# A change to a kernel

A Trainium2 kernel in Tile. Each change is traced through the code before it is run; then its result is given, and at the end why.

## The inputs

From the reference program:

~~~python
kernel_name = 'mk_hybrid_d1_jaxref_r8_52dbc0'
~~~

The reference program's inputs, by name, type and shape:

~~~text
L0_attn_a_x: float32 [4, 1024, 128]
L0_attn_a_Wq: float32 [128, 128]
L0_attn_a_Wk: float32 [128, 128]
L0_attn_a_Wv: float32 [128, 128]
L0_attn_a_Wo: float32 [128, 128]
L0_attn_b_ln_g: float32 [128]
L0_attn_b_ln_b: float32 [128]
L0_attn_b_W_in: float32 [128, 512]
L0_attn_b_conv_w: float32 [256, 4]
L0_attn_b_conv_b: float32 [256]
L0_attn_b_W_xp: float32 [256, 40]
L0_attn_b_W_dt: float32 [8, 256]
L0_attn_b_b_dt: float32 [256]
L0_attn_b_A_log: float32 [256, 16]
L0_attn_b_D_param: float32 [256]
L0_attn_b_W_out: float32 [256, 128]
L0_attn_b_res_scale: float32 [1]
L0_ffn_k0: bool [256, 512]
L0_ffn_k1: bool [512, 512]
L0_ffn_k2: bool [512, 128]
L0_ffn_s0: float32 []
L0_ffn_s1: float32 []
L0_ffn_s2: float32 []
~~~

## The kernel

This version passes the check below. Parts that the changes do not touch are left out, as marked.

~~~python
from contextlib import ExitStack, contextmanager
from itertools import chain
import concourse.bass as bass
import concourse.tile as tile
from concourse import bass_utils, mybir
from concourse._compat import with_exitstack
F32 = mybir.dt.float32
BF16 = mybir.dt.bfloat16
I32 = mybir.dt.int32
U8 = mybir.dt.uint8
F32R = mybir.dt.float32r
AF = mybir.ActivationFunctionType
ALU = mybir.AluOpType
AX = mybir.AxisListType
PSUM = bass.MemoryType.PSUM
P = 128
B, T, C = 4, 1024, 128
NP = B // 2
R = 64
NT = T // R
H, HD = 16, 8
W = 32
SCALE = HD**-0.5
NEG = -1.0e30
EPS = 1e-5
FF = 512
E, N, DC, DR = 256, 16, 4, 8
NH = E // P
CH = 512
@with_exitstack
def hybrid_kernel(ctx: ExitStack, tc: tile.TileContext, x, Wq, Wk, Wv, Wo, ln_g, ln_b, W_in, conv_w,
# ... lines 32 to 34 left out
    class InOrder:
        def __init__(self, engine):
            self.engine = engine
        def __getattr__(self, name):
            def issue(*args, **kwargs):
                ins = getattr(self.engine, name)(*args, **kwargs)
                return tc.keep_in_program_order(ins) if keep else ins
            return issue
    ve, te, sc, gp = (InOrder(e) for e in (nc.vector, nc.tensor, nc.scalar, nc.gpsimd))
    const = ctx.enter_context(tc.tile_pool(name="const", bufs=1))
    xpool = ctx.enter_context(tc.tile_pool(name="xpool", bufs=1))
    small = ctx.enter_context(tc.tile_pool(name="small", bufs=4))
    dram = ctx.enter_context(tc.tile_pool(name="dram", bufs=1, space=bass.MemoryType.DRAM))
    pools = []
    def bank(name):
        return pools[-1].tile([P, CH], F32, tag="ps", name=name)
    @contextmanager
    def banks(n):
        with tc.tile_pool(name=f"psum{len(pools)}", bufs=n, space=PSUM) as pool:
            pools.append(pool)
            yield
            pools.pop()
    xs = []
    for bp in range(NP):
        t = xpool.tile([P, NT, C], F32, tag=f"x{bp}", name=f"x{bp}")
        xs.append(t)
    def load_x(bp, cs, second):
        for c in cs:
            for b2 in range(2):
                (second if b2 else nc.sync).dma_start(
                    xs[bp][b2 * R : (b2 + 1) * R, 4 * c : 4 * c + 4, :],
                    x[2 * bp + b2].rearrange("(m r) c -> r m c", r=R)[:, 4 * c : 4 * c + 4, :],
                )
    ident = const.tile([P, P], F32, name="ident")
    prev_mask = const.tile([P, W], I32, name="prev_mask")
    own_t = const.tile([P, W], F32, name="own_t")
    prev_t = const.tile([P, W], F32, name="prev_t")
    HB = H // 2
    head_of = const.tile([P, HB], F32, name="head_of")
    k0s = const.tile([P, 2, FF], U8, name="k0s")
    k1s = const.tile([P, 4, FF], U8, name="k1s")
    k2s = const.tile([P, 4, C], U8, name="k2s")
    scal = const.tile([P, 4], F32, name="scal")
    def load_mlp():
        for t, k in ((k0s, k0), (k1s, k1), (k2s, k2)):
            nc.sync.dma_start(t, k.rearrange("(i p) f -> p i f", p=P))
        for i, s in enumerate((s0, s1, s2, res_scale)):
            nc.sync.dma_start(scal[:, i : i + 1], s.partition_broadcast(P))
    def tables(stats, scales):
        with tc.tile_pool(name="setup", bufs=1) as setup:
            row = setup.tile([P, P], I32, name="row")
            gp.iota(row, pattern=[[0, P]], base=0, channel_multiplier=1)
            col = setup.tile([P, P], I32, name="col")
# ... lines 88 to 92 left out
            eight = setup.tile([P, HB], I32, name="eight")
# ... lines 94 to 103 left out
    spread_ids = const.tile([P, 2, N], I32, name="spread_ids")
    neg = const.tile([P, 1], F32, name="neg")
    nc.gpsimd.memset(neg, NEG)
    warm = const.tile([P, 1], F32, name="warm")
    minus_half = const.tile([P, 8], F32, name="minus_half")
    nc.gpsimd.memset(minus_half, -0.5)
    one_t = const.tile([P, 1], F32, name="one_t")
    nc.gpsimd.memset(one_t, 1.0)
    among_scans = [False]
    def ln_sums(src, name, soon=False):
        n = src.shape[1]
        st = small.tile([P, n, 6], F32, tag="st", name=f"st_{name}")
        mv = small.tile([P, n, 2], F32, tag="mv", name=f"mv_{name}")
# ... lines 117 to 137 left out
    def ln_stats(src, name, soon):
        n = src.shape[1]
        mv = yield from ln_sums(src, name, soon)
        yield Piece(gp=1.7)
        rs = small.tile([P, 2, n], F32, tag="rs", name=f"rs_{name}")
        gp.tensor_scalar_add(rs[:, 0], mv[:, :, 1], EPS)
        gp.tensor_tensor(rs[:, 0], rs[:, 0], minus_half[:, :n], ALU.pow)
        gp.tensor_scalar_mul(rs[:, 1], mv[:, :, 0], -1.0)
        gp.tensor_mul(rs[:, 1], rs[:, 1], rs[:, 0])
        yield Piece()
        return rs
    def ln_apply(dst, src, scale, bias):
        for i in range(src.shape[1]):
            sc.activation(
                dst[:, i, :], src[:, i, :], AF.Identity, bias=bias[:, i : i + 1], scale=scale[:, i : i + 1]
            )
    def attention(actx):
        wp = actx.enter_context(tc.tile_pool(name="attw", bufs=1))
        ap2 = actx.enter_context(tc.tile_pool(name="att2", bufs=2))
        ap3 = actx.enter_context(tc.tile_pool(name="att3", bufs=3))
        pw = actx.enter_context(tc.tile_pool(name="attps", bufs=1, space=PSUM))
        pr = actx.enter_context(tc.tile_pool(name="attpr", bufs=5, space=PSUM))
        tiles = [(bp, m) for bp in range(NP) for m in range(NT)]
        def spare(name):
            return pr.tile([P, CH], F32, tag="pr", name=name)
        kxs = [wp.tile([P, 4, HB, P], F32, name=f"kx{i}") for i in range(2)]
        VQ = W + 4
        vbs = [wp.tile([P, 16, 4, VQ], F32, name=f"vb{i}") for i in range(2)]
        wqkv = wp.tile([P, 3, C], F32, name="wqkv")
        woT = wp.tile([P, C], F32, name="woT")
        wsrc = ap3.tile([P, 4, C], F32, name="wsrc", tag="prod")
# ... lines 169 to 174 left out
        def weights_in():
            wt = spare("wt")
            for i in range(4):
                te.transpose(wt[:, i * C : (i + 1) * C], wsrc[:, i], ident)
            sc.copy(wqkv.rearrange("p i c -> p (i c)"), wt[:, : 3 * C])
            sc.copy(woT, wt[:, 3 * C :])
        norms, sums = {}, {}
        def stats(cc, tiles_of=range(4)):
            bp, c = divmod(cc, NT // 4)
            if cc not in sums:
                sums[cc] = small.tile([P, 4, 2], F32, tag="mva", name=f"mva{cc}", bufs=2)
            mv = sums[cc]
            for i in tiles_of:
                st = small.tile([P, 6], F32, tag="sta", name=f"sta{cc}_{i}", bufs=2)
                ve.bn_stats(st, xs[bp][:, 4 * c + i, :])
                ve.bn_aggr(mv[:, i, :], st)
        def scales(cc):
            mv = sums.pop(cc)
            rs = norms[cc] = small.tile([P, 2, 4], F32, tag="rsa", name=f"rsa{cc}", bufs=2)
            gp.tensor_scalar_add(rs[:, 0], mv[:, :, 1], EPS)
            gp.tensor_tensor(rs[:, 0], rs[:, 0], minus_half[:, :4], ALU.pow)
            gp.tensor_scalar_mul(rs[:, 1], mv[:, :, 0], -1.0)
            gp.tensor_mul(rs[:, 1], rs[:, 1], rs[:, 0])
# ... lines 198 to 203 left out
        kv = [ap2.tile([P, NT, 2 * C], F32, name=f"kv{bp}", tag="kv") for bp in range(NP)]
        vS = [ap2.tile([P, C, NT], F32, name=f"vS{bp}", tag="vS") for bp in range(NP)]
        prep = {}
        def prep_steps(cc):
            bp, c = divmod(cc, NT // 4)
            yield
            xn = ap2.tile([P, 4, C], F32, name=f"xn{cc}", tag="xn")
# ... lines 211 to 221 left out
            xnT = ap2.tile([P, CH], F32, name=f"xnT{cc}", tag="xnT")
# ... lines 223 to 227 left out
            def project(i):
                pn = spare(f"pn{cc}_{i}")
                te.matmul(
                    pn[:, : 3 * C], xnT[:, i * P : (i + 1) * P], wqkv.rearrange("p i c -> p (i c)"),
                    start=True, stop=True,
                )
                return pn
            qs = ap2.tile([P, 4, C], F32, name=f"qs{cc}", tag="qs")
            def keep_rows(i, pn):
                m = 4 * c + i
                sc.copy(qs[:, i], pn[:, :C])
                sc.copy(kv[bp][:, m], pn[:, C : 3 * C])
                sc.copy(vS[bp][:, :, m], pn[:, 2 * C : 3 * C])
            yield
            kx = kxs[cc % 2]
            qT = ap2.tile([P, CH], F32, name=f"qT{cc}", tag="qT")
# ... lines 244 to 250 left out
            else:
                kT = ap2.tile([P, CH], F32, name=f"kT{cc}", tag="kT")
# ... lines 253 to 267 left out
            vd = dram.tile([4, P, C], F32, name=f"vd{cc}")
            nc.sync.dma_start(vd.rearrange("t p c -> p t c"), kv[bp][:, 4 * c : 4 * c + 4, C:])
            vr = ap2.tile([P, 16, C], F32, name=f"vr{cc}", tag="vr")
# ... lines 271 to 276 left out
        def scores(i):
# ... lines 278 to 281 left out
            ps = psum["s", i] = pw.tile([P, H, 2, W], F32, name=f"ps{i}", tag="ps")
# ... lines 283 to 298 left out
            S[i] = ap2.tile([P, H, W + NT - 1], F32, name=f"S{i}", tag="S")
        def keep_scores(i):
            sc.copy(S[i][:, :, :W], psum["s", i][:, :, 0, :])
        def product(i):
            bp, m = tiles[i]
            if m:
                prods[i] = ap3.tile([P, NT - 1, C], F32, name=f"prod{i}", tag="prod")
                gp.tensor_tensor(
                    prods[i][:, :m], kv[bp][:, :m, :C],
                    prep[i // 4][2][:, i % 4 : i % 4 + 1, :].to_broadcast([P, m, C]), ALU.mult,
                )
# ... lines 310 to 323 left out
        def softmax_scores(i):
            bp, m = tiles[i]
            n = W + m
            s = S[i]
            if m:
                ve.tensor_reduce(
                    s[:, :, W:n].rearrange("p h m -> p m h"),
                    prods.pop(i)[:, :m].rearrange("p m (h d) -> p m h d", h=H), AX.X, ALU.add,
                )
            mx = pw.tile([P, H], F32, name=f"mx{i}", tag="mx")
            ve.tensor_reduce(mx, s[:, :, :n], AX.X, ALU.max)
            ve.tensor_tensor(s[:, :, :n], s[:, :, :n], mx.unsqueeze(2).to_broadcast([P, H, n]), ALU.subtract)
        def softmax_exp(i):
            m = tiles[i][1]
            e = ap3.tile([P, H * (W + NT - 1)], F32, name=f"E{i}", tag="E")
            E[i] = e[:, : H * W], e[:, H * W : H * (W + m)].rearrange("p (h m) -> p h m", h=H)
            s = S.pop(i)
            sc.activation(
                E[i][0].rearrange("p (h k) -> p h k", h=H), s[:, :, :W], AF.Exp, scale=SCALE
            )
            if m:
                sc.activation(E[i][1], s[:, :, W : W + m], AF.Exp, scale=SCALE)
        def strided_products(i):
            bp, m = tiles[i]
            if m:
                prodv[i] = ap3.tile([P, C, NT - 1], F32, name=f"prodv{i}", tag="prod")
                gp.tensor_tensor(
                    prodv[i][:, :, :m].rearrange("p (h d) m -> p h d m", h=H),
                    vS[bp][:, :, :m].rearrange("p (h d) m -> p h d m", h=H),
                    E[i][1].unsqueeze(2).to_broadcast([P, H, HD, m]), ALU.mult,
                )
        def strided(i):
            bp, m = tiles[i]
            sums_of = outs[i] = ap2.tile([P, 4, VQ], F32, name=f"or{i}", tag="or")
            if not m:
                gp.memset(sums_of, 0.0)
            else:
                ve.tensor_reduce(
                    sums_of[:, :, :W], prodv.pop(i)[:, :, :m].rearrange("p (j c) m -> p j c m", j=4), AX.X, ALU.add
                )
                ve.tensor_reduce(
                    sums_of[:, :, W:], E[i][1].rearrange("p (j a) m -> p j a m", j=4), AX.X, ALU.add
                )
        def weights(i):
            e = E[i][0]
            pt = psum["t", i] = spare(f"pt{i}")
            for j in range(4):
                te.transpose(pt[:, j * P : (j + 1) * P], e[:, j * P : (j + 1) * P], ident)
        def weights_own(i):
            eo = ap2.tile([P, 16, W], F32, name=f"eo{i}", tag="eo")
            pt3 = psum["t", i].rearrange("p (a q) -> p a q", q=W)
            ve.tensor_tensor(eo, pt3, own_t.unsqueeze(1).to_broadcast([P, 16, W]), ALU.mult)
            ep = ap2.tile([P, 16, W], F32, name=f"ep{i}", tag="ep")
            ew[i] = eo, ep
        def weights_all(i):
            sc.copy(ew[i][1].rearrange("p a q -> p (a q)"), psum.pop(("t", i)))
        def weights_before(i):
            eo, ep = ew[i]
            gp.tensor_sub(ep, ep, eo)
        def spread_values(cc, heads):
            vr = prep[cc][3]
            for a in heads:
                rows = slice(a * W, (a + 1) * W)
                src = vr[rows].rearrange("k g (j a d) -> k (g j) a d", j=4, d=HD)
                dst = vbs[cc % 2][rows].rearrange("k g j c -> k (g j) c")[:, :, :W]
                dst = dst.rearrange("k j (a d) -> k j a d", d=HD)
                sc.copy(dst[:, :, a], src[:, :, a])
        def values(i):
            bp, m = tiles[i]
            eo, ep = (t.rearrange("p (j g) q -> p j g q", g=4) for t in ew.pop(i))
            def value(g, j):
                k, g = divmod(4 * i + g, 16)
                return vbs[k % 2][:, g, j]
            pa = spare(f"pa{i}")[:, : 4 * VQ]
            psum["a", i] = pa.rearrange("p (j c) -> p j c", j=4)
            te.matmul(
                pa, ident, outs.pop(i).rearrange("p j c -> p (j c)"), start=True, stop=False, skip_group_check=True
            )
            for j in range(4):
# ... lines 403 to 414 left out
        def divide(i):
            pa = psum.pop(("a", i))
            rden = small.tile([P, 4, 4], F32, name=f"rden{i}", tag="rden", bufs=2)
            ve.reciprocal(rden, pa[:, :, W:])
            o = outs[i] = ap2.tile([P, C], F32, name=f"o{i}", tag="o")
            ve.tensor_tensor(
                o.rearrange("p (j a d) -> p j a d", j=4, a=4),
                pa[:, :, :W].rearrange("p j (a d) -> p j a d", a=4),
                rden.unsqueeze(3).to_broadcast([P, 4, 4, HD]), ALU.mult,
            )
        def turn_out(i):
            psum["o", i] = spare(f"po{i}")
            te.transpose(psum["o", i][:, :P], outs.pop(i), ident)
        def keep_out(i):
            outs[i] = ap2.tile([P, P], F32, name=f"oT{i}", tag="oT")
            sc.copy(outs[i], psum.pop(("o", i))[:, :P])
        def project_out(i):
            psum["y", i] = spare(f"py{i}")
            te.matmul(psum["y", i][:, :C], outs.pop(i), woT, start=True, stop=True)
        def residual(i):
            bp, m = tiles[i]
            ve.tensor_add(xs[bp][:, m, :], xs[bp][:, m, :], psum.pop(("y", i))[:, :C])
        LEAD = 7
        starts = {(3 if cc == 1 else 4 * cc) - LEAD: cc for cc in range(len(tiles) // 4)}
        preps = []
        last = len(tiles)
        for i in range(-LEAD, last + 5):
            def at(k, stage):
                if 0 <= i + k < last:
                    stage(i + k)
# ... lines 445 to 469 left out
            for p in preps:
                next(p, None)
            at(-4, turn_out)
            at(-3, values)
            at(-4, keep_out)
            for p in preps:
                next(p, None)
            cc, step = divmod(i + LEAD, 4)
            if cc + 2 < last // 4:
                stats(cc + 2, range(step, step + 1))
                if step == 3:
                    scales(cc + 2)
# ... lines 482 to 488 left out
    class Piece:
        def __init__(self, banks=0, evict=False, same=False, ready=None, urgent=False, lump=False, loose=False, **us):
            self.banks, self.us, self.evict, self.same, self.ready = banks, us, evict, same, ready
            self.loose = loose
            self.urgent, self.lump = urgent, lump
        def hurries(self):
            return self.urgent() if callable(self.urgent) else self.urgent
    def fill(us, banks=1, ready=None, **more):
        return Piece(banks, pe=us, ready=ready, **more)
    def more(us):
        return Piece(pe=us, same=True)
    def urgent(**us):
        return Piece(urgent=True, **us)
    def evict(lump=False, **us):
        return Piece(evict=True, lump=lump, **us)
    class Work:
        def __init__(self, pieces):
            self.pieces = pieces
            self.held = 0
            self.since = 0.0
            self.count = 0
            self.next = next(pieces, None)
        def run(self):
            self.held = self.next.banks + (0 if self.next.evict else self.held)
            self.count += 1
            self.next = next(self.pieces, None)
        def may(self):
            return self.next is not None and (self.next.ready is None or self.next.ready())
    def weave(*works):
        while any(w.next for w in works):
            for w in works:
                if w.may():
                    w.run()
    fw = ctx.enter_context(tc.tile_pool(name="ffnw", bufs=1))
    fx = ctx.enter_context(tc.tile_pool(name="ffnx", bufs=2))
    with tc.tile_pool(name="kload", bufs=1) as kl:
        sign = fw.tile([P, 2], F32, name="sign")
        below = fw.tile([P, 2], F32, name="below")
# ... lines 527 to 529 left out
        total = fw.tile([P, 1], F32, name="total")
# ... lines 531 to 534 left out
        twice = fw.tile([P, 2], F32, name="twice")
        ve.tensor_scalar_mul(twice, sign, 2.0)
        w0 = fw.tile([P, FF], F32R, name="w0")
        diff = kl.tile([P, FF], F32, name="diff")
        ve.tensor_sub(diff, k0s[:, 0], k0s[:, 1])
        ve.tensor_scalar_mul(w0, diff, twice[:, 0:1])
        w1 = fw.tile([P, 4, FF], F32R, name="w1")
        ve.tensor_scalar(w1, k1s, twice[:, 1:2], sign[:, 1:2], ALU.mult, ALU.subtract)
        w2 = fw.tile([P, 4, C], F32R, name="w2")
        ve.tensor_scalar(w2, k2s, 2.0, -1.0, ALU.mult, ALU.add)
    waste = fw.tile([P, C], F32, name="waste")
    fed = set()
    CT = NT // 4
    HALF = CT // 2
    h1_free = [True]
    def mlp(u, tiles, split, pool, lane, own=None, soon=False, hasty=False, stats=None):
        nt = tiles.shape[1]
        cols = nt * C
        parts = 2 if split else 1
        kind = F32R if split else F32
        def wt(w):
            return w if split else w.bitcast(F32)
        def empty(dsts, srcs, relu):
            n = len(srcs)
            yield Piece(n if split else 0, evict=True, sc=0.57 * n, same=soon or hasty)
            for dst, bk in zip(dsts, srcs):
                if relu:
                    sc.activation(dst[:, 0], bk, AF.Relu)
                else:
                    sc.copy(dst[:, 0], bk)
            if split:
                yield evict(ve=0.68 * n)
                for dst, bk in zip(dsts, srcs):
# ... lines 568 to 570 left out
                    else:
                        ve.tensor_sub(dst[:, 1], bk, high)
        if stats is None:
            stats = yield from ln_stats(tiles, f"f{u}", soon)
        yield Piece(sc=1.6)
        xn = fx.tile([P, nt, C], F32, name=f"fxn{u}", tag=f"fxn{lane}", bufs=1)
        ln_apply(xn, tiles, stats[:, 0], stats[:, 1])
        yield fill(0.8)
        tp = bank(f"ftp{u}")[:, :cols]
        for i in range(nt):
            te.transpose(tp[:, i * P : (i + 1) * P], xn[:, i, :], ident)
        xnT = pool.tile([P, 2, cols], kind, name=f"fxnT{u}", tag=f"fxnT{lane}")
        yield from empty([xnT], [tp], False)
        for f0 in (0, 2):
            yield fill(1.1 if split else 1.8, 2, ready=(lambda: own or h1_free[0]) if f0 == 0 else None, loose=f0 == 2)
            if f0 == 0:
                if own:
                    h1 = own(u)
                else:
                    h1 = pool.tile([P, 4, 2, cols], kind, name=f"h1{u}", tag="h1")
                    h1 = [h1[:, f] for f in range(4)]
                    h1_free[0] = False
                h2 = pool.tile([P, 4, cols], F32, name=f"h2{u}", tag=f"h2{lane}")
            pf = [bank(f"pf{u}_{f0 + f}")[:, :cols] for f in range(2)]
            for f in range(2):
                w = wt(w0[:, (f0 + f) * P : (f0 + f + 1) * P])
                for s in range(parts):
                    te.matmul(pf[f], w, xnT[:, s], start=s == 0, stop=s == parts - 1)
            yield from empty(h1[f0 : f0 + 2], pf, True)
        for f0 in (0, 2):
            yield fill(2.05 if split else 1.8, 2, loose=f0 == 2)
            pg = [bank(f"pg{u}_{f0 + f}")[:, :cols] for f in range(2)]
            for f in range(2):
                for i in range(4):
                    if (i == 0 and f) or (i == 2 and not split):
                        yield more(2.05 if split else 1.8)
                    w = wt(w1[:, i, (f0 + f) * P : (f0 + f + 1) * P])
                    for s in range(parts):
                        te.matmul(pg[f], w, h1[i][:, s], start=i + s == 0, stop=i == 3 and s == parts - 1)
            yield evict(sc=1.2)
            for f in range(2):
                sc.activation(h2[:, f0 + f], pg[f], AF.Relu)
        if not own:
            h1_free[0] = True
        for i in range(nt):
            if i == 0:
                yield fill(2.0)
                po = bank(f"pfo{u}")[:, :cols]
            elif i == 2:
                yield more(2.0)
            for f in range(4):
                te.matmul(
                    po[:, i * C : (i + 1) * C], h2[:, f, i * P : (i + 1) * P], w2[:, f].bitcast(F32),
                    start=f == 0, stop=f == 3,
                )
        yield evict(ve=0.7)
        xc = tiles.rearrange("p m c -> p (m c)")
        ve.scalar_tensor_tensor(xc, po, total, xc, ALU.mult, ALU.add)
    def early(bp, c, *args):
        yield from mlp(f"a{bp}_{c}", xs[bp][:, 4 * c : 4 * c + 4, :], True, *args, hasty=bp == 1 and c < HALF)
        fed.add(("a", bp, c))
    def late(bp, c, *args):
        f = c // HALF
        yield Piece(ready=lambda: all(("o", b, f) in fed for b in (2 * bp, 2 * bp + 1)), same=True)
        tiles = xs[bp][:, 4 * c : 4 * c + 4, :]
        yield from mlp(f"b{bp}_{c}", tiles, True, *args)
        for b2 in range(2):
            nc.sync.dma_start(
                out[2 * bp + b2].rearrange("(m r) c -> r m c", r=R)[:, 4 * c : 4 * c + 4, :],
                tiles[b2 * R : (b2 + 1) * R],
            )
    def late_batch(b, groups, *args):
        yield Piece(ready=lambda: ("o", b, 1) in fed, same=True)
        g = slice(groups[0], groups[-1] + 1)
        tiles = own_x[b][:, g]
        stats = own_stats[b][:, :, g] if b in own_stats else None
        yield from mlp(f"c{b}_{groups[0]}", tiles, True, *args, soon=True, stats=stats)
        nc.sync.dma_start(out[b, T // 2 :].rearrange("(g p) c -> p g c", p=P)[:, g], tiles)
    mw = ctx.enter_context(tc.tile_pool(name="mamw", bufs=1))
    mn = ctx.enter_context(tc.tile_pool(name="mamn", bufs=2))
    f1 = ctx.enter_context(tc.tile_pool(name="ffn1", bufs=1))
    def vec(name, src, n):
        t = mw.tile([P, n], F32, name=name)
        nc.gpsimd.dma_start(t, src.rearrange("(h p) -> p h", p=P))
        return t
    g_t, b_t = vec("ln_g", ln_g, 1), vec("ln_b", ln_b, 1)
    cb_t, bdt_t, dp_t = vec("cb", conv_b, NH), vec("bdt", b_dt, NH), vec("dp", D_param, NH)
    w_in = mw.tile([P, 2 * E], F32, name="w_in")
    nc.sync.dma_start(w_in, W_in)
    w_xp = mw.tile([P, NH, 6 * N + DR], F32, name="w_xp")
    xp = W_xp.rearrange("(h p) r -> p h r", p=P)
    for i in range(3):
        nc.gpsimd.dma_start(w_xp[:, :, 2 * N * i : 2 * N * (i + 1)], xp[:, :, DR:])
    nc.gpsimd.dma_start(w_xp[:, :, 6 * N :], xp[:, :, :DR])
    w_dt = mw.tile([6 * N + DR, E], F32, name="w_dt")
    nc.gpsimd.dma_start(w_dt[6 * N :, :], W_dt)
    a_t = mw.tile([P, NH, N], F32, name="a_t")
# ... lines 668 to 670 left out
    w_out = mw.tile([P, NH, C], F32, name="w_out")
    nc.sync.dma_start(w_out, W_out.rearrange("(h p) c -> p h c", p=P))
    gp.tensor_scalar_mul(w_out, w_out, scal[:, 3:4])
    w_conv = mw.tile([P, DC, E], F32, name="w_conv")
    with tc.tile_pool(name="cload", bufs=1) as cl:
        taps = cl.tile([P, E, DC], F32, name="taps")
        nc.sync.dma_start(taps, conv_w.partition_broadcast(P))
        ve.tensor_mul(
            w_conv, w_in[:, :E].unsqueeze(1).to_broadcast([P, DC, E]), taps.rearrange("p e k -> p k e")
        )
    skip_d = mw.tile([P, NH, P], F32, name="skip_d")
    for h in range(NH):
        gp.tensor_scalar_mul(skip_d[:, h], ident, dp_t[:, h : h + 1])
    carry = [mw.tile([P, NH, N], F32, name=f"carry{b2}") for b2 in range(2)]
    spread = mw.tile([P, N, P], BF16, name="spread")
    minus_i = mw.tile([4 * N, 4 * N], BF16, name="minus_i")
    ve.tensor_scalar_mul(minus_i, ident[: 4 * N, : 4 * N], -1.0)
    parts_in_order = [(b, f) for bp in range(NP) for f in range(2) for b in (2 * bp, 2 * bp + 1)]
    order_of = {k: i for i, k in enumerate(parts_in_order)}
    units = [(b, f, n) for b, f in parts_in_order for n in range(N)]
    PER = N
    mamba_in, mamba_pre, prepared = {}, {}, set()
    now = [0]
    def mamba_norm(bp, c):
        u = f"{bp}_{c}"
        f = c // HALF
        tiles = xs[bp][:, 4 * c : 4 * c + 4, :]
        before = order_of[2 * bp, f] - 4
        yield Piece(
            same=True, ready=lambda: ("a", bp, c) in fed and (before < 0 or (*parts_in_order[before + 1], 0) in prepared)
        )
        mv = yield from ln_sums(tiles, f"z{u}", soon=bp == 0)
        yield Piece(gp=2.7)
        rs = small.tile([P, 5, 4], F32, tag="rs2", name=f"rs_z{u}", bufs=2)
        gp.tensor_scalar_add(rs[:, 0], mv[:, :, 1], EPS)
        gp.tensor_scalar(rs[:, 1], mv[:, :, 1], 1.0 + EPS, EPS * EPS, ALU.mult, ALU.add)
        both = rs[:, 0:2].rearrange("p a n -> p (a n)")
        gp.tensor_tensor(both, both, minus_half, ALU.pow)
        gp.tensor_scalar_mul(rs[:, 4], mv[:, :, 0], -1.0)
        gp.tensor_mul(rs[:, 2:4], rs[:, 0:2], rs[:, 4:5].to_broadcast([P, 2, 4]))
        gp.tensor_scalar_add(rs[:, 0], rs[:, 0], 1.0)
        yield Piece()
        yield Piece(sc=1.6)
        xn = fx.tile([P, 4, C], F32, name=f"mxn{u}", tag="mxn", bufs=1)
        ln_apply(xn, tiles, rs[:, 1], rs[:, 3])
        if c % HALF == 0:
            to = mamba_in[bp, f] = mn.tile([P, 2, DC - 1 + CH], F32, name=f"mxnT{bp}_{f}", tag="mxnT")
            if f:
                gp.tensor_copy(to[:, :, : DC - 1], mamba_in[bp, 0][:, :, CH:])
            else:
                gp.memset(to[:, :, : DC - 1], 0.0)
        yield fill(0.8)
        tp = bank(f"mtp{u}")
        for i in range(4):
            te.transpose(tp[:, i * P : (i + 1) * P], xn[:, i, :], ident)
        yield Piece(sc=1.6, same=True)
        ln_apply(tiles, tiles, rs[:, 0], rs[:, 2])
        yield evict(sc=0.6)
        t0 = DC - 1 + c % HALF * 4 * R
        sc.activation(
            mamba_in[bp, f][:, :, t0 : t0 + 4 * R].rearrange("p b (m r) -> p m b r", r=R),
            tp.rearrange("p (m b r) -> p m b r", b=2, r=R), AF.Identity, bias=b_t, scale=g_t,
        )
        fed.add(("n", bp, c))
    def gate_of(v, gate, xnT):
        yield fill(1.8, 2, loose=True)
        pz = [bank(f"pz{v}_{h}") for h in range(NH)]
        for h in range(NH):
            te.matmul(pz[h], w_in[:, E + h * P : E + (h + 1) * P], xnT[:, DC - 1 :], start=True, stop=True)
        yield evict(lump=True, sc=3.8)
        for h in range(NH):
            sc.activation(gate[:, h], pz[h], AF.Silu)
    def mamba_pre_half(b, f):
        bp, b2, place = b // 2, b % 2, order_of[b, f]
        yield Piece(
            ready=lambda: all(("n", bp, c) in fed for c in range(f * HALF, (f + 1) * HALF))
            and (place < 4 or ("o", *parts_in_order[place - 4]) in fed),
            same=True,
        )
        v = f"{b}_{f}"
        xnT = mamba_in[bp, f][:, b2, :]
        gate = m2.tile([P, NH, CH], F32, name=f"gate{v}", tag="gate", bufs=4)
        if place:
            yield from gate_of(v, gate, xnT)
        yield Piece(same=True, ready=lambda: place < 3 or now[0] >= (place - 2) * PER + 3)
        def late():
            return now[0] >= (place - 1) * PER - 1
        def hurry():
            return now[0] >= place * PER - 8
        def urgent(**us):
            return Piece(urgent=hurry, **us)
        u2 = m2.tile([P, NH, CH], F32, name=f"u2{v}", tag="u2", bufs=3)
        for h in range(NH):
            for k in range(DC):
                if h + k == 0:
                    yield fill(1.8, 2, urgent=hurry, loose=True)
                    pc = [bank(f"pc{v}_{h}") for h in range(NH)]
                elif k % 2 == 0:
                    yield Piece(pe=1.8, urgent=hurry)
# ... lines 770 to 772 left out
        yield evict(lump=True, sc=3.9)
        for h in range(NH):
            sc.activation(u2[:, h], pc[h], AF.Silu, bias=cb_t[:, h : h + 1])
        yield Piece(same=True, ready=lambda: place < 2 or late())
        dt = m2.tile([P, NH, CH], F32, name=f"dt{v}", tag="dt")
        du = m2.tile([P, NH, CH], F32, name=f"du{v}", tag="du")
        bc = m2.tile([6 * N, CH], BF16, name=f"bc{v}", tag="bc")
        bd = dram.tile([N, CH], F32, name=f"bd{v}")
        dtl = m1.tile([6 * N + DR, CH], F32, name=f"dtl{v}", tag="dtl")
        mamba_pre[b, f] = gate, u2, dt, du, bc, bd
        yield urgent()
        yield fill(1.8, urgent=hurry)
        px = bank(f"px{v}")
        for h in range(NH):
            te.matmul(px[: 6 * N + DR], w_xp[:, h], u2[:, h], start=h == 0, stop=h == NH - 1)
        res = dtl
        w = m1.tile([N, CH], F32, name=f"w{v}", tag="w")
# ... lines 790 to 794 left out
        else:
            yield Piece(1, evict=True, sc=1.8)
            sc.copy(bc, px[: 6 * N])
        sc.copy(dtl[6 * N :], px[6 * N : 6 * N + DR])
        sc.copy(w, px[:N])
        nc.sync.dma_start(bd, w)
        prepared.add((b, f, "b"))
        if not place:
            sc.copy(bc[: 4 * N], res[: 4 * N])
        else:
            for rows in (4 * N, 2 * N):
                yield urgent(pe=0.5)
                te.matmul(
                    px[:rows], minus_i[:rows, :rows], bc[:rows], start=False, stop=True, skip_group_check=True
                )
                yield Piece(1 if rows == 4 * N else 0, evict=True, sc=0.6)
                sc.copy(bc[:rows], px[:rows])
        yield fill(1.8, 2, urgent=hurry)
        pd = [bank(f"pd{v}_{h}") for h in range(NH)]
        for h in range(NH):
            te.matmul(pd[h], w_dt[6 * N :, h * P : (h + 1) * P], dtl[6 * N :], start=True, stop=True)
        yield evict(lump=True, sc=3.9)
        for h in range(NH):
            sc.activation(dt[:, h], pd[h], AF.Softplus, bias=bdt_t[:, h : h + 1])
        if not place:
            ve.tensor_sub(res[: 2 * N], res[: 2 * N], bc[: 2 * N])
        yield urgent(sc=0 if place else 0.6)
        if not place:
            sc.copy(bc[: 2 * N], res[: 2 * N])
        for h in range(NH):
            yield urgent(gp=1.3)
            gp.tensor_mul(du[:, h], dt[:, h], u2[:, h])
            prepared.add((b, f, h))
        if not place:
            yield from gate_of(v, gate, xnT)
    def mamba_out(bp, f):
        pair = [(2 * bp + b2, f) for b2 in range(2)]
        yield Piece(ready=lambda: all(("g", *k) in fed for k in pair), same=True)
        for q in range(HALF):
            yield fill(2.0)
            po = bank(f"pmo{bp}_{f}{q}")
            for b2 in range(2):
                if b2:
                    yield more(2.0)
                gate = mamba_pre[pair[b2]][0]
                for i in range(4):
                    t0 = (4 * q + i) * R
                    for h in range(NH):
                        te.matmul(
                            po[b2 * R : (b2 + 1) * R, i * C : (i + 1) * C], gate[:, h, t0 : t0 + R], w_out[:, h],
                            start=h == 0, stop=h == NH - 1,
                        )
            yield evict(ve=0.7)
            c = f * HALF + q
            xc = xs[bp][:, 4 * c : 4 * c + 4, :].rearrange("p m c -> p (m c)")
            ve.tensor_add(xc, xc, po)
        fed.update(("o", *k) for k in pair)
    own_x, own_stats = {}, {}
    def mamba_out_own(b):
        yield Piece(ready=lambda: ("g", b, 1) in fed, same=True)
        gate = mamba_pre[b, 1][0]
        rows = slice((b % 2) * R, (b % 2 + 1) * R)
        final = b == B - 1
        own_x[b] = fx.tile([P, 4, C], F32, name=f"ox{b}", tag="ox_last" if final else "mxn", bufs=1)
        yield fill(2.1)
        po = bank(f"pmo{b}_own")
        for g in range(4):
            if g == 2:
                yield more(2.1)
            cols = slice(g * C, (g + 1) * C)
            for h in range(NH):
                te.matmul(
                    po[:, cols], gate[:, h, g * P : (g + 1) * P], w_out[:, h], start=h == 0, stop=False,
                    skip_group_check=True,
                )
            for k in range(2):
                te.matmul(
                    po[k * R : (k + 1) * R, cols], ident[rows, rows], xs[b // 2][rows, NT // 2 + 2 * g + k, :],
                    start=False, stop=True, skip_group_check=True,
                )
        yield evict(sc=0.6)
        if final:
            st = small.tile([P, 4, 6], F32, tag="st", name="st_last")
            mv = small.tile([P, 4, 2], F32, tag="mv", name="mv_last")
            for g in range(4):
                ve.bn_stats(st[:, g], po[:, g * C : (g + 1) * C])
            for g in range(4):
                ve.bn_aggr(mv[:, g], st[:, g])
            rs = own_stats[b] = small.tile([P, 2, 4], F32, tag="rs", name="rs_last")
            gp.tensor_scalar_add(rs[:, 0], mv[:, :, 1], EPS)
            gp.tensor_tensor(rs[:, 0], rs[:, 0], minus_half[:, :4], ALU.pow)
            ve.scalar_tensor_tensor(rs[:, 1], mv[:, :, 0], -1.0, rs[:, 0], ALU.mult, ALU.mult)
        sc.copy(own_x[b].rearrange("p g c -> p (g c)"), po)
        fed.add(("o", b, 1))
    def scans(wide, ready):
        bss, dbs, das, hss = {}, {}, {}, {}
        py = {}
        last = len(units) - 1
        def load_b(i):
            if i <= last and i % 2 == 0:
                b, f, n = units[i]
                ready(b, f, "b")
                bss[i] = m2.tile([P, 2, CH], F32, name=f"bs{i}", tag="bs", bufs=2)
                nc.sync.dma_start(bss[i], mamba_pre[b, f][5][n : n + 2, :].partition_broadcast(P))
        def drive(i):
            if i <= last:
                b, f, n = units[i]
                ready(b, f, NH - 1)
                dbs[i] = m2.tile([P, NH, CH], F32, name=f"db{i}", tag="db", bufs=3)
                bs = bss[i - n % 2][:, n % 2]
                gp.tensor_tensor(dbs[i], mamba_pre[b, f][3], bs.unsqueeze(1).to_broadcast([P, NH, CH]), ALU.mult)
        def decay(i, h):
            if i <= last:
                b, f, n = units[i]
                das[i, h] = wide.tile([P, CH], F32, name=f"da{i}_{h}", tag="da", bufs=2)
                sc.activation(das[i, h], mamba_pre[b, f][2][:, h], AF.Exp, scale=a_t[:, h, n : n + 1])
        def fold(i):
            h = i % 2
            k = i - 2 - h
            if 0 <= k <= last:
                gp.tensor_add(hss[k + 1][:, h], hss[k + 1][:, h], hss[k][:, h])
        def total(i):
            h = 1 - i % 2
            k = i - 3 - h
            if not 0 <= k <= last:
                return
            b, f, n = units[k]
            if n == 0:
                py[b, f, h] = wide.tile([P, CH], F32, name=f"pys{b}_{f}{h}", tag=f"pys{h}")
                te.matmul(py[b, f, h], skip_d[:, h], mamba_pre[b, f][1][:, h], start=True, stop=False)
            te.matmul(py[b, f, h], ident, hss[k + 1][:, h], start=False, stop=n == N - 2)
        def gated(i):
            h = i % 2
            k = i - 4 - h
            if not 0 <= k <= last:
                return False
            b, f, n = units[k]
            if n == N - 2:
                gate = mamba_pre[b, f][0]
                ve.tensor_mul(gate[:, h], gate[:, h], py.pop((b, f, h)))
                if h == NH - 1:
                    fed.add(("g", b, f))
            return n == N - 2
        done = {}
        def after(*keys):
            return [done.get(k, 0.0) for k in keys]
# ... lines 941 to 948 left out
        for i, (b, f, n) in enumerate(units):
# ... lines 950 to 956 left out
            pc = wide.tile([P, CH], F32, name=f"pcc{i}", tag="pcc")
            te.matmul(pc, spread[: 6 * N, n, :], mamba_pre[b, f][4], start=True, stop=True)
            done["pcc", i] = spend("pe", 0.4, *after(("hc", i - 1)))
            hs = m2.tile([P, NH, CH], F32, name=f"hs{i}", tag="hs")
            db = dbs.pop(i)
            for h in range(NH):
                first = carry[b % 2][:, h, n : n + 1] if f else 0.0
                ve.tensor_tensor_scan(hs[:, h], das.pop((i, h)), db[:, h], first, ALU.mult, ALU.add)
                done["hs", i, h] = spend("ve", 1.235 if f else 1.175, *after(("da", i, h), ("db", i)))
            decay(i + 1, 0)
# ... lines 967 to 969 left out
            if f == 0:
                sc.copy(carry[b % 2][:, :, n : n + 1], hs[:, :, CH - 1 :])
            decay(i + 1, 1)
            done["da", i + 1, 1] = spend("sc", 0.67 if f else 0.86, *after(("hs", i, 1)))
            if gated(i):
                spend("ve", 0.68, *after(("sum", i - 1)))
            hss[i] = m2.tile([P, NH, CH], F32, name=f"hc{i}", tag="hc", bufs=6)
# ... lines 977 to 986 left out
    SPARE = 3
    times = dict(pe=0.0, ve=0.0, sc=0.0, gp=0.0)
    works = []
    def spend(engine, us, *others):
        times[engine] = max(times[engine], *others, 0.0) + us
        return times[engine]
    def ends(w):
        t, found, waits = 0.0 if w.next.loose else w.since, {}, False
        for k, us in w.next.us.items():
            waits = waits or (k == "ve" and t > max(times[k], found.get(k, 0.0)) + 0.1)
            t = found[k] = max(times[k], t) + us
        return found, waits
    def issue(w):
        for k, us in w.next.us.items():
            owed[k] -= us
        found, _ = ends(w)
        times.update(found)
        if found:
            w.since = max(w.since, max(found.values()) + 0.1)
        w.run()
    RATES = {"pe": 2.9, "ve": 1.2, "sc": 2.4, "gp": 1.2}
    owed = dict.fromkeys(RATES, 0.0)
    emptied = set()
    def evictions(lumps=True, forced=False):
        emptied.clear()
        for w in works:
            while w.next is not None and w.next.evict and (lumps or not w.next.lump):
                if not forced and (ends(w)[1] or any(w.since > times[k] + 0.8 for k in w.next.us)):
                    break
                hasty = w.next.same
                issue(w)
                emptied.add(w)
                if w.held and not hasty:
                    break
    def pieces(until, lumps=True):
        forced = not until
        evictions(lumps, forced)
        for k, rate in RATES.items():
            owed[k] = min(max(owed[k], -2 * rate) + (0 if forced else rate / 2), rate / 2)
        left = SPARE - sum(w.held for w in works)
        for w in works[:-2] + sorted(works[-2:], key=lambda w: w.count):
            moved = w in emptied and now[0] < len(units) - 10
            while w.may() and not w.next.evict and w.next.banks <= left:
                if moved and not w.next.same and not (forced and w in emptied):
                    break
                if not (forced or w.next.hurries()):
                    if any(us and owed[k] <= 0 for k, us in w.next.us.items()):
                        break
                    if "pe" in w.next.us and ends(w)[0]["pe"] > until:
                        break
                left -= w.next.banks
                issue(w)
                moved = True
            if forced and moved:
                break
    def ready(*part):
        while part not in prepared:
            pieces(None)
    def stream(*kinds):
        for k in kinds:
            yield from k
    work = ExitStack()
    m1 = work.enter_context(tc.tile_pool(name="mam1", bufs=1))
    m2 = work.enter_context(tc.tile_pool(name="mam2", bufs=2))
    def in_scan_buffers(u):
        return [m2.tile([P, 2, CH], F32R, name=f"h1{u}_{f}", tag="hc", bufs=6) for f in range(4)]
    first_half = range(HALF)
    second_half = range(HALF, CT)
    lanes = [
        Work(stream(
            early(0, lane, f1, lane, *[in_scan_buffers] * lane),
            early(0, 2 + lane, f1, lane),
            early(1, lane, f1, lane),
            early(1, 2 + lane, f1, lane),
            *(late(0, 2 * q + lane, f1, lane) for q in range(CT // 2)),
            late(1, lane, f1, lane),
            *(late_batch(B - 2, range(4), f1, lane) for _ in range(lane, 1)),
        ))
        for lane in range(2)
    ]
    with banks(8):
        first = [
            Work(stream(*(mamba_norm(0, c) for c in first_half))),
            Work(mamba_pre_half(*parts_in_order[0])),
        ]
        turn = 0
        while (*parts_in_order[0], NH - 1) not in prepared:
            turn += 1
            if turn == 12:
                ve.tensor_tensor(
                    spread,
                    spread_ids[:, 0].unsqueeze(2).to_broadcast([P, N, P]),
                    spread_ids[:, 1].unsqueeze(2).to_broadcast([P, N, P]),
                    ALU.is_equal,
                )
            wanted = first[-1].may() and "pe" in first[-1].next.us
            for w in first + ([] if wanted else lanes):
                if w.may():
                    w.run()
        for w in lanes:
            while w.next.evict or w.held:
                w.run()
    with banks(SPARE), tc.tile_pool(name="wide", bufs=1, space=PSUM) as wide:
        keep.append(True)
        works.extend([
            first[-1],
            Work(stream(*(mamba_pre_half(*k) for k in parts_in_order[1:]))),
            Work(stream(*(mamba_norm(0, c) for c in second_half), *(mamba_norm(1, c) for c in range(CT)))),
            Work(stream(mamba_out(0, 0), mamba_out(0, 1), mamba_out(1, 0), mamba_out_own(B - 2))),
            *lanes,
        ])
        among_scans[0] = True
        scans(wide, ready)
        among_scans[0] = False
        works.insert(0, Work(mamba_out_own(B - 1)))
        while any(w.next for w in works):
            able = [
                w for w in works if w.may() and (w.next.evict or w.next.banks <= SPARE - sum(v.held for v in works))
            ]
            issue(min(able, key=lambda w: max(ends(w)[0].values(), default=w.since)))
        keep.clear()
    with banks(8):
        work.close()
        with tc.tile_pool(name="ffn_last", bufs=1) as pool:
            def own(u):
                return [pool.tile([P, 2, 2 * C], F32R, name=f"h1{u}_{f}", tag=f"h1{u}_{f}") for f in range(4)]
            weave(*(Work(late_batch(B - 1, range(2 * k, 2 * k + 2), pool, k, own)) for k in range(2)))
_INS = ["L0_attn_a_x", "L0_attn_a_Wq", "L0_attn_a_Wk", "L0_attn_a_Wv", "L0_attn_a_Wo",
        "L0_attn_b_ln_g", "L0_attn_b_ln_b", "L0_attn_b_W_in", "L0_attn_b_conv_w", "L0_attn_b_conv_b",
        "L0_attn_b_W_xp", "L0_attn_b_W_dt", "L0_attn_b_b_dt", "L0_attn_b_A_log", "L0_attn_b_D_param",
        "L0_attn_b_W_out", "L0_attn_b_res_scale", "L0_ffn_k0", "L0_ffn_k1", "L0_ffn_k2",
        "L0_ffn_s0", "L0_ffn_s1", "L0_ffn_s2"]
def kernel(**inputs):
    import numpy as np
    import concourse.bacc as bacc
    nc = bacc.Bacc("TRN2", target_bir_lowering=False, num_devices=1)
    arrays, args = {}, []
    for name in _INS:
        a = np.ascontiguousarray(inputs[name])
        if a.ndim == 0:
            a = a.reshape(1)
        arrays[f"in_{name}_dram"] = a
        args.append(nc.dram_tensor(f"in_{name}_dram", a.shape, mybir.dt.from_np(a.dtype), kind="ExternalInput").ap())
    args.append(nc.dram_tensor("out_0_dram", (B, T, C), F32, kind="ExternalOutput").ap())
    with tile.TileContext(nc) as tc:
        hybrid_kernel(tc, *args)
    r = bass_utils.run_bass_kernel_spmd(nc, [arrays], core_ids=[0])
    return r.results[0]["out_0_dram"]
~~~

## The check

Each version is built for the chip and then run in the instruction-level simulator with its race detector on. The run must end, and the outputs must be finite and agree with the reference within bounds. A version can fail by a data race, a semaphore race, a deadlock, NaN or inf, wrong values, a read of memory that it has not written, or a refusal by the build. The simulator fills memory that was never written with NaN and refuses most reads of bytes that still belong to an earlier tile. Tile gives a tile its slot at its first write; tiles of one tag take their slots in the order in which the code first writes them, while other ready work may be reordered; a deadlock over slots is found when the kernel is built. The race detector takes semaphore waits and drains, with what follows from them, as order. Queue order serves between TensorE's matmuls and transposes, except in the row-tile case below; on another engine it does not order a compute instruction's write after an earlier compute instruction's read, whatever the distance. It also counts as data races, when nothing orders them, two engines on one PSUM bank and 32-partition quadrant, reads included; two matmuls from different row tiles of one tiling mode into one bank and quadrant; and two Pool instructions in which different Q7 cores both read or both write the same 16 partitions, the cores being counted from each operand's start partition. A wait on an engine's compute instruction covers its earlier compute instructions. Most reads of SBUF or PSUM bytes last written under another tensor's name are refused, padding included.

## Change 1, to the kernel above

~~~diff
--- before.py
+++ after.py
@@ -639,13 +639,15 @@
                 out[2 * bp + b2].rearrange("(m r) c -> r m c", r=R)[:, 4 * c : 4 * c + 4, :],
                 tiles[b2 * R : (b2 + 1) * R],
             )
-    def late_batch(b, groups, *args):
-        yield Piece(ready=lambda: ("o", b, 1) in fed, same=True)
+    def late_batch(b, f, groups, *args):
+        yield Piece(ready=lambda: ("o", b, f) in fed, same=True)
         g = slice(groups[0], groups[-1] + 1)
-        tiles = own_x[b][:, g]
-        stats = own_stats[b][:, :, g] if b in own_stats else None
-        yield from mlp(f"c{b}_{groups[0]}", tiles, True, *args, soon=True, stats=stats)
-        nc.sync.dma_start(out[b, T // 2 :].rearrange("(g p) c -> p g c", p=P)[:, g], tiles)
+        tiles = own_x[b, f][:, g]
+        stats = own_stats[b, f][:, :, g] if (b, f) in own_stats else None
+        yield from mlp(f"c{b}_{f}{groups[0]}", tiles, True, *args, soon=bool(f), stats=stats)
+        to = out[b, f * (T // 2) : (f + 1) * (T // 2)].rearrange("(g p) c -> p g c", p=P)
+        nc.sync.dma_start(to[:, g], tiles)
+        fed.add(("b", b, f, groups[0]))
     mw = ctx.enter_context(tc.tile_pool(name="mamw", bufs=1))
     mn = ctx.enter_context(tc.tile_pool(name="mamn", bufs=2))
     f1 = ctx.enter_context(tc.tile_pool(name="ffn1", bufs=1))
@@ -850,14 +852,15 @@
             ve.tensor_add(xc, xc, po)
         fed.update(("o", *k) for k in pair)
     own_x, own_stats = {}, {}
-    def mamba_out_own(b):
-        yield Piece(ready=lambda: ("g", b, 1) in fed, same=True)
-        gate = mamba_pre[b, 1][0]
+    def mamba_out_own(b, f):
+        free = ("b", b, 0, 0) if f else ("n", 1, CT - 1)
+        yield Piece(ready=lambda: ("g", b, f) in fed and free in fed, same=True)
+        gate = mamba_pre[b, f][0]
         rows = slice((b % 2) * R, (b % 2 + 1) * R)
-        final = b == B - 1
-        own_x[b] = fx.tile([P, 4, C], F32, name=f"ox{b}", tag="ox_last" if final else "mxn", bufs=1)
+        final = b == B - 1 and f == 1
+        own_x[b, f] = fx.tile([P, 4, C], F32, name=f"ox{b}_{f}", tag="mxn" if b == B - 2 else "ox", bufs=1)
         yield fill(2.1)
-        po = bank(f"pmo{b}_own")
+        po = bank(f"pmo{b}_{f}own")
         for g in range(4):
             if g == 2:
                 yield more(2.1)
@@ -869,7 +872,7 @@
                 )
             for k in range(2):
                 te.matmul(
-                    po[k * R : (k + 1) * R, cols], ident[rows, rows], xs[b // 2][rows, NT // 2 + 2 * g + k, :],
+                    po[k * R : (k + 1) * R, cols], ident[rows, rows], xs[b // 2][rows, f * (NT // 2) + 2 * g + k, :],
                     start=False, stop=True, skip_group_check=True,
                 )
         yield evict(sc=0.6)
@@ -880,12 +883,12 @@
                 ve.bn_stats(st[:, g], po[:, g * C : (g + 1) * C])
             for g in range(4):
                 ve.bn_aggr(mv[:, g], st[:, g])
-            rs = own_stats[b] = small.tile([P, 2, 4], F32, tag="rs", name="rs_last")
+            rs = own_stats[b, f] = small.tile([P, 2, 4], F32, tag="rs", name="rs_last")
             gp.tensor_scalar_add(rs[:, 0], mv[:, :, 1], EPS)
             gp.tensor_tensor(rs[:, 0], rs[:, 0], minus_half[:, :4], ALU.pow)
             ve.scalar_tensor_tensor(rs[:, 1], mv[:, :, 0], -1.0, rs[:, 0], ALU.mult, ALU.mult)
-        sc.copy(own_x[b].rearrange("p g c -> p (g c)"), po)
-        fed.add(("o", b, 1))
+        sc.copy(own_x[b, f].rearrange("p g c -> p (g c)"), po)
+        fed.add(("o", b, f))
     def scans(wide, ready):
         bss, dbs, das, hss = {}, {}, {}, {}
         py = {}
@@ -1059,8 +1062,8 @@
             early(1, lane, f1, lane),
             early(1, 2 + lane, f1, lane),
             *(late(0, 2 * q + lane, f1, lane) for q in range(CT // 2)),
-            late(1, lane, f1, lane),
-            *(late_batch(B - 2, range(4), f1, lane) for _ in range(lane, 1)),
+            late_batch(B - 2 + lane, 0, range(4), f1, lane),
+            late_batch(B - 2, 1, range(2 * lane, 2 * lane + 2), f1, lane),
         ))
         for lane in range(2)
     ]
@@ -1092,13 +1095,13 @@
             first[-1],
             Work(stream(*(mamba_pre_half(*k) for k in parts_in_order[1:]))),
             Work(stream(*(mamba_norm(0, c) for c in second_half), *(mamba_norm(1, c) for c in range(CT)))),
-            Work(stream(mamba_out(0, 0), mamba_out(0, 1), mamba_out(1, 0), mamba_out_own(B - 2))),
+            Work(stream(mamba_out(0, 0), mamba_out(0, 1), *(mamba_out_own(*k) for k in parts_in_order[4:-1]))),
             *lanes,
         ])
         among_scans[0] = True
         scans(wide, ready)
         among_scans[0] = False
-        works.insert(0, Work(mamba_out_own(B - 1)))
+        works.insert(0, Work(mamba_out_own(B - 1, 1)))
         while any(w.next for w in works):
             able = [
                 w for w in works if w.may() and (w.next.evict or w.next.banks <= SPARE - sum(v.held for v in works))
@@ -1110,7 +1113,7 @@
         with tc.tile_pool(name="ffn_last", bufs=1) as pool:
             def own(u):
                 return [pool.tile([P, 2, 2 * C], F32R, name=f"h1{u}_{f}", tag=f"h1{u}_{f}") for f in range(4)]
-            weave(*(Work(late_batch(B - 1, range(2 * k, 2 * k + 2), pool, k, own)) for k in range(2)))
+            weave(*(Work(late_batch(B - 1, 1, range(2 * k, 2 * k + 2), pool, k, own)) for k in range(2)))
 _INS = ["L0_attn_a_x", "L0_attn_a_Wq", "L0_attn_a_Wk", "L0_attn_a_Wv", "L0_attn_a_Wo",
         "L0_attn_b_ln_g", "L0_attn_b_ln_b", "L0_attn_b_W_in", "L0_attn_b_conv_w", "L0_attn_b_conv_b",
         "L0_attn_b_W_xp", "L0_attn_b_W_dt", "L0_attn_b_b_dt", "L0_attn_b_A_log", "L0_attn_b_D_param",
~~~

### Trace

1. The diff in order, using NT=16, CT=4, HALF=2, CH=512.
 - `late_batch` takes `f`; it reads `own_x[b, f]` and `own_stats[b, f]`, writes half `f` of `out[b]`, and adds `("b", b, f, groups[0])` to `fed`. `soon` becomes `bool(f)`.
 - `mamba_out_own` takes `f`; it gains a second condition, `free`. Tag "mxn" for b=2 and "ox" for b=3 (formerly "ox_last"); the bank is named `pmo{b}_{f}own`; the xs index is `f * (NT // 2) + 2 * g + k`.
 - `own_stats` and `own_x` keys become pairs; `("o", b, f)` is fed.
 - Lanes: `late(1, lane)` and lane 0's old batch give way to one four-group batch for half 0 and one two-group batch for half 1.
 - Fourth work: `mamba_out(1, 0)` and `mamba_out_own(B - 2)` become own outputs for `parts_in_order[4:-1]`.
 - The last own output and the final weave pass f=1.

2. Coverage of the output. `parts_in_order` is (0,0),(1,0),(0,1),(1,1),(2,0),(3,0),(2,1),(3,1). The slice `[4:-1]` is (2,0),(3,0),(2,1), and (3,1) is inserted after the scans. Batches 0 and 1 still go through `late(0, ...)`. Lane 0 stores out[2] rows 0..511, lane 1 stores out[3] rows 0..511. For out[2] rows 512..1023, lane 0 takes groups 0,1 and lane 1 takes groups 2,3. The weave stores out[3] rows 512..1023 in two pairs of groups. Each row of batches 2 and 3 is written once.

3. Index check for f=0. In group g, partition p=k*64+r holds time g*128+p=(2g+k)*64+r. The gate slice `gate[:, h, g * P : (g + 1) * P]` gives those 128 times. The residual is `xs[1][rows, 2 * g + k, :]`, with m=2g+k, and x is stored by `"(m r) c -> r m c"`. At g=0,k=0 this is m=0; at g=2,k=1 it is m=5; at g=3,k=1 it is m=7. For f=1 it runs 8..15 as before. The store's `"(g p) c -> p g c"` is the same arrangement.

4. Does the residual carry everything `mamba_out(1, 0)` used to add? That function added `po` onto xs; now `ident[rows, rows]` brings xs into the bank. xs[1] must already hold the result of `ln_apply(tiles, tiles, rs[:, 0], rs[:, 2])`. The condition `("n", 1, CT - 1) in fed` is met only after mamba_norm(1,3), and the stream issues chunks 0..3 in order, so chunks 0 and 1 are written first in the code. Tile then tracks the read. Nothing later reads xs[1] half 0, since `late(1, lane)` is gone.

5. PSUM flags in the new banks. Each g opens with `start=h == 0` over 128 partitions of its 128 columns. By the Trainium skill's PSUM page that clears the written bits of the whole bank, not its data. At g=1, columns 0..127 are already finished, so losing their bits costs nothing. The identity matmuls, `start=False`, add where h=0 set bits. They use one row tile per bank: rows 0..63 for b=2, 64..127 for b=3. The gate matmuls use the full 128 rows. Two different row tiles of one tiling mode never meet in one bank here; the bank holds one b. The column halves k=0 and k=1 are different quadrants.

6. Slot of "mxn", one buffer. Its users are mamba_norm's `xn`, then ox2_0, then ox2_1. Could ox2_0 be first written before a later norm's `xn`, which would cross the order? `free` for f=0 is ("n",1,3), the last norm, so no `xn` follows. Could ox2_1 be written while ox2_0 still has unissued readers? Its `free` is `("b", 2, 0, 0)`, added after the DMA of the four-group batch, whose `groups[0]` is 0. All readers are therefore earlier in the code, and Tile waits on their completion. Closed by `fed.add(("b", b, f, groups[0]))`.

7. Slot of "ox", one buffer. ox3_0 is written by own(3,0), read by lane 1's batch, stored; ("b",3,0,0) is then fed, and own(3,1) waits for it. ox3_1 lives until the weave. `fx` stays open to the end. Size is 4*128*4=2048 bytes, as "ox_last" had, so SBUF does not grow on this account.

8. Circular readiness? Own(2,0) needs g(2,0) and n(1,3). n(1,3) needs ("a",1,3), from lane 1's fourth early, and a prepared part: before=2 gives `parts_in_order[3]`=(1,1). None of those needs a batch-2 or batch-3 output. Own(3,0) needs g(3,0). Own(2,1) needs g(2,1) and b(2,0), from lane 0, which needs o(2,0). Own(3,1) needs b(3,0), from lane 1, which needs o(3,0). Lane 1's following batch needs o(2,1). The chain runs one way. The mamba_pre gates for places 4..7 need `("o", *parts_in_order[place - 4])`, that is (0,0)..(1,1), still fed by `mamba_out(0, 0)` and `mamba_out(0, 1)` at the front of the same work.

9. Can the final loop have an empty `able`? Own(3,1) waits with no bank, because its first piece precedes `fill(2.1)`. A lane stopped at `h1_free` holds none either: the `empty` before it ends in an eviction with 0 banks. The lane owning h1 can then take its 2 of 3 banks, and own's one bank ends in an eviction, always allowed. `min` therefore has a candidate while something is unfinished.

10. Two-group mlp inside the lanes: cols=256. `h1` is [P,4,2,256] in f1 tag "h1", smaller than the 512-column user; `fxnT{lane}` and `h2{lane}` shrink likewise. Each is written over 0..255 and read over 0..255. `bank(...)[:, :cols]` limits PSUM reads the same way. `nt`=2 skips the `i == 2` piece. The final weave's batches already use this width, including F32R products.

11. What is new at width two is `ln_stats` without ready-made stats. `rs` is [P,2,2], `minus_half[:, :n]` is [P,2], and both agree with mv [P,2,2]. `ln_sums` is partly left out; its visible part sizes `st` and `mv` from `src.shape[1]`. Its handling of n=2 cannot be read, and nothing printed contradicts it. `soon=False` for half 0 is what `late` passed.

12. Tag "rs", 4 buffers. rs_last is held from own(3,1) to the weave. After it at most the two half-1 batches of b=2 allocate an "rs"; the weave receives stats and allocates none. The slots do not run out. "st" and "mv" behave likewise.

13. Two lanes share ox2_1. Lane 0 touches groups 0..1, lane 1 groups 2..3; the residual write `xc` and the DMA use the same slice. Names "c2_00", "c2_10", "c2_12", "c3_00", "c3_10" and "c3_12" differ, and banks "pmo2_0own", "pmo3_0own" do not meet `pmo{bp}_{f}{q}`.

14. Weighing. No fault was followed to a failure. The riskiest new access is the write of ox2_1 into the single "mxn" slot after ox2_0, closed by `free = ("b", b, 0, 0) if f`. The remaining doubt lies in the unseen part of `ln_sums` at n=2 and in the scheduling under forced pieces. The forecast is that the version passes.

Verdict before the run: it passes the check (chance of passing: 84 in 100).

### Result

The version passed the check. It also gave the right result on a Trainium2 chip.

## Why change 1 passed

A near version deadlocked:

~~~text
DeadlockException: Deadlock detected!
Tile ox2_1_7888 (needed by I-7968, InstTensorCopy from kernel.py::40) is waiting for a slot of tag 'mxn' of pool 'ffnx' (bufs=1); all of that tag's slots are held by ox2_0_6926.
Tile bs126_8115 (needed by I-8116, InstDMACopy from kernel.py::899) is waiting for a slot of tag 'bs' of pool 'mam2' (bufs=2); all of that tag's slots are held by bs122_7984, bs124_8047.
Tile pfc3_00_0_8013 (needed by I-8015, InstMatmult from kernel.py::40) is waiting for a slot of tag 'ps' of pool 'psum0' (bufs=3); all of that tag's slots are held by pgc2_00_2_7969, pgc2_00_3_7970, pmo2_1own_7923.
[cut]
~~~

From that version to this one:

~~~diff
--- before.py
+++ after.py
@@ -648,4 +648,5 @@
         to = out[b, f * (T // 2) : (f + 1) * (T // 2)].rearrange("(g p) c -> p g c", p=P)
         nc.sync.dma_start(to[:, g], tiles)
+        fed.add(("b", b, f, groups[0]))
     mw = ctx.enter_context(tc.tile_pool(name="mamw", bufs=1))
     mn = ctx.enter_context(tc.tile_pool(name="mamn", bufs=2))
@@ -817,5 +818,5 @@
         yield evict(lump=True, sc=3.9)
         for h in range(NH):
-            sc.activation(dt[:, h], pd[h], AF.Relu, bias=bdt_t[:, h : h + 1])
+            sc.activation(dt[:, h], pd[h], AF.Softplus, bias=bdt_t[:, h : h + 1])
         if not place:
             ve.tensor_sub(res[: 2 * N], res[: 2 * N], bc[: 2 * N])
@@ -853,5 +854,6 @@
     own_x, own_stats = {}, {}
     def mamba_out_own(b, f):
-        yield Piece(ready=lambda: ("g", b, f) in fed and ("n", 1, CT - 1) in fed, same=True)
+        free = ("b", b, 0, 0) if f else ("n", 1, CT - 1)
+        yield Piece(ready=lambda: ("g", b, f) in fed and free in fed, same=True)
         gate = mamba_pre[b, f][0]
         rows = slice((b % 2) * R, (b % 2 + 1) * R)
~~~

The riskiest place is the single "mxn" slot of pool "ffnx", which `ox2_0` and `ox2_1` share. The rule to keep, while engines are held in program order, is that the next tile of that tag may be first written only after every reader of the last one has been issued.

The passing version holds this with `free = ("b", b, 0, 0) if f`. That key is added after the whole four-group batch, including its `scalar_tensor_tensor` and its output DMA.

Of the lines that differ, the one from `AF.Relu` to `AF.Softplus` changes no tile, slot or condition. The near version waited only for `("g", b, f)` and `("n", 1, CT - 1)`. There `sc.copy(own_x[b, f]...)` for `ox2_1` was issued as I-7968 while lane 0's batch on `ox2_0` was unfinished. The banks `pgc2_00_2_7969` and `pgc2_00_3_7970`, numbered right after it, belong to that batch.

The message says the copy waits for a slot held by `ox2_0_6926`. ScalarE instructions there go through `tc.keep_in_program_order`, so the batch's later `sc.activation` on those two banks likely stands behind the copy. The batch then never reaches the last readers of `ox2_0`. Those two banks and `pmo2_1own_7923` fill all 3 "ps" slots, so `pfc3_00_0` waits too. The message is cut, and the part printed does not show the ScalarE link.

The trace in hindsight. The forecast was right. Step 6 decided it: it asked whether `ox2_1` could be written while `ox2_0` had unissued readers, and closed it with `fed.add(("b", b, f, groups[0]))`, a line the near version lacked, together with the `free` condition that tests it. Step 8's one-way chain of conditions and step 9's non-empty `able` agree with the run.

Step 11 rested on the left-out `ln_sums` at n=2, and step 14 kept a doubt about forced pieces; the passing run settles both for this version. The trace did not name how program order on ScalarE turns an early copy into a cycle.

To carry over. When a change makes two results share a one-buffer tag while engines are held in program order, check that the second result's first write is gated on a mark set after the first one's last reader is issued, not merely on its own inputs being ready.
